# A change to a kernel

A Trainium2 kernel in raw Bass. Each change is traced through the code before it is run; then its result is given, and at the end why.

## The inputs

The reference program's inputs, by name, type and shape:

~~~text
x: float32 [2, 1024, 256]
ctx_1024: float32 [2, 64, 256]
mask_BxSxS2_ik1: int32 [2, 1024, 64]
L0_xattn_Wq: float32 [256, 256]
L0_xattn_bq: float32 [256]
L0_xattn_Wk: float32 [256, 256]
L0_xattn_bk: float32 [256]
L0_xattn_Wv: float32 [256, 256]
L0_xattn_bv: float32 [256]
L0_xattn_Wo: float32 [256, 256]
L0_xattn_bo: float32 [256]
L0_ffn_P_w: float32 [64, 256]
L0_ffn_U1: float32 [12, 64]
L0_ffn_U2: float32 [12, 64]
L0_ffn_U3: float32 [12, 64]
L0_ffn_W1: float32 [12, 256, 256]
L0_ffn_W2: float32 [12, 256, 256]
L0_ffn_b2: float32 [12, 256]
~~~

## The kernel

This version passes the check below. Parts that the changes do not touch are left out, as marked.

~~~python
from contextlib import ExitStack
import concourse.bass as bass
from concourse import mybir
ALU = mybir.AluOpType
ACT = mybir.ActivationFunctionType
AX_X = mybir.AxisListType.X
F32 = mybir.dt.float32
F32R = mybir.dt.float32r
BF16 = mybir.dt.bfloat16
I32 = mybir.dt.int32
U32 = mybir.dt.uint32
P = 128
# ... lines 13 to 15 left out
TOP_K = 3
def xattn_ffn_kernel(nc: bass.Bass, x, mask, ctx_t, wq_t, bq, wk_t, bk, wv_t, bv, wo_t, bo,
                     p_w, u_t, w1_t, w2_t, b2, out):
    BATCH, SEQ, D = x.shape
# ... lines 20 to 22 left out
    C = D // P
    TPB = SEQ // P
    T = BATCH * TPB
    EXPERTS = w1_t.shape[1]
    PAIRS = EXPERTS // 2
    ROUTES = 3 * EXPERTS
# ... lines 29 to 31 left out
    CHUNKS = 2 * PAIRS
    RING = 3
    SCALE = float(DK) ** -0.5
    assert 2 * KEYS == P and C == 2 and EXPERTS % 2 == 0 and CHUNKS == T - 4
# ... lines 36 to 41 stand in the diff
    assert REGION % P == 0 and (REGION // P) * EXPERTS <= 256
    def slot1(t):
        return t if t <= S else 2 * t - S - 1
# ... lines 45 to 47 left out
    HALF = P // 2
    KBD = 7
    V_SET = KBD + 2 * BATCH
    SETUP = V_SET + 2
    ROW = 32
    SUMS = EXPERTS + 1
# ... lines 54 to 61 stand in the diff
        def sem(name):
            return ctx.enter_context(nc.semaphore(name))
        x_all = sb("x_all", [P, T, D])
# ... lines 65 to 75 left out
        u_sb = sb("u_sb", [p_w.shape[0], ROUTES])
        b2_sb = sb("b2_sb", [3 * ROW, D])
        stage = sb("stage", [P, RING, C, 2 * D])
        ident = sb("ident", [P, P])
# ... lines 80 to 144 left out
        before = sb("before", [P, P], BF16)
        ones_b = sb("ones_b", [P, P], BF16)
        picked = sb("picked", [P, EXPERTS], BF16)
        taken = sb("taken", [P, EXPERTS], BF16)
        at_rank = sb("at_rank", [P, EXPERTS, TOP_K])
        h_rows = nc.dram_tensor("h_rows", (ZERO_ROW + P, D), F32)
        y_rows = nc.dram_tensor("y_rows", (BLOCKS * P, D), F32)
# ... lines 152 to 154 left out
        w_all = per_tile[:, base:base + T * 3 * TOP_K].bitcast(F32).rearrange("p (t r k) -> p t r k", t=T, r=3)
        base += T * 3 * TOP_K
        h_row = per_tile[:, base:base + S * TOP_K].rearrange("p (t k) -> p t k", t=S)
        base += S * TOP_K
        y_row = per_tile[:, base:base + S * TOP_K].rearrange("p (t k) -> p t k", t=S)
        flat = lambda w: w[:, :, :].rearrange("p c n -> p (c n)")
        prob_f, prob_tf, s_df, stage_f = flat(prob), flat(prob_t), flat(s_d), stage[:, :, :, :].rearrange("p r c n -> p (r c n)")
        quarter = lambda w, i: w[:, i * D:(i + 1) * D]
# ... lines 163 to 169 stand in the diff
        bt_l = [quarter(kbd_lf, i).rearrange("p (c t) -> p c t", c=C) for i in range(HT)]
        w2_h, w2_l = (w[:, PAIRS:CHUNKS, :, :].rearrange("p n c o -> p (n c o)") for w in (w_h, w_l))
        zero_rows = wo_sb[:, 0, :]
        consts = flat(wv_sb)
        region_of, marks, w_step = (consts[:, i * 16:i * 16 + EXPERTS] for i in range(3))
        lane, lane_row = consts[:, 48:49], consts[:, 49:50]
        row_end, row_count, blocks_of, block_end, region_left, ended = (
# ... lines 177 to 189 stand in the diff
        banks = ctx.enter_context(nc.psum_tensor("banks", [P, 8, 512], F32))
        ps_s = banks[:, 0:2, :].rearrange("p b (h k) -> p (b h) k", k=KEYS)
        ps_pt = banks[:, 2:4, :].rearrange("p b n -> p (b n)").rearrange("p (j t) -> p j t", t=P)
        ps_v = banks[:, 4, 0:HP * 2 * VW]
        ps_x = banks[:, 5, 0:D].rearrange("p (c t) -> p c t", c=C)
        ps_a = banks[:, 6, 0:D].rearrange("p (c t) -> p c t", c=C)
        ps_o = banks[:, 6, 0:D]
        ps_q = banks[:, 7, 0:D].rearrange("p (c t) -> p c t", c=C)
        ps_o_last = banks[:, 7, P:P + D]
        ps_g = banks[:, 6, 0:C * ROUTES].rearrange("p (c r) -> p c r", c=C)
        ps_t = banks[:, 5, 0:D].rearrange("p (c t) -> p c t", c=C)
        ps_c3 = banks[0:3 * ROW, 7, 0:P]
# ... lines 202 to 208 stand in the diff
                                 .to_broadcast([P, 2 * C, HPG, KEYS]),
                                 head_in[:, :].unsqueeze(1).unsqueeze(3).to_broadcast([P, 2 * C, HPG, KEYS]),
                                 ALU.mult).then_inc(signal, 1)
        def place_low_keys(engine, b, signal):
            engine.tensor_tensor(kbd_l[:, b, :, :, :],
# ... lines 214 to 216 left out
        def mask_keys(engine, b, signal):
            engine.wait_ge(mask_in[b], 16)
            engine.tensor_scalar(mask_bias[:, b * TPB:(b + 1) * TPB, :], mask_all[:, b * TPB:(b + 1) * TPB, :],
# ... lines 220 to 260 left out
        xf_copied, xf_hi, xf_lo = sem("xf_copied"), sem("xf_hi"), sem("xf_lo")
# ... lines 262 to 264 left out
        z_copied = sem("z_copied")
        shift2_ready = sem("shift2_ready")
        rank_consts = sem("rank_consts")
        sel_set, rank_done, rank_used, row_set, taken_set = (
# ... lines 269 to 282 stand in the diff
        pair_done = sem("pair_done")
        acc = sem("acc")
# ... lines 285 to 294 left out
        def _(sp):
            sp.dma_start(wk_sb[:, :, :], rows(wk_t)).then_inc(k_in, 16)
            sp.dma_start(x_all[:, 0:1, :], x_dram[0][:, 0:1, :]).then_inc(x_in[0], 16)
            sp.dma_start(wq_sb[:, :, :], rows(wq_t)).then_inc(q_in, 16)
            sp.dma_start(x_all[:, 1:2, :], x_dram[0][:, 1:2, :]).then_inc(x_in[1], 16)
            sp.dma_start(mask_all[:, 0:TPB, :], mask_dram[0]).then_inc(mask_in[0], 16)
            sp.dma_start(wv_sb[:, :, :], rows(wv_t)).then_inc(v_in, 16)
            sp.dma_start(bv_sb[:, :], bv.partition_broadcast(P)).then_inc(bv_in, 16)
            sp.dma_start(bo_sb[:, :], bo.partition_broadcast(P)).then_inc(bo_in, 16)
            sp.dma_start(x_all[:, 2:TPB, :], x_dram[0][:, 2:TPB, :]).then_inc(x_in[2], 16)
            sp.dma_start(wo_sb[:, :, :], rows(wo_t)).then_inc(o_in, 16)
            sp.dma_start(pw_sb[:, :], p_w).then_inc(ffn_in, 16)
            sp.dma_start(u_sb[:, :], u_t).then_inc(ffn_in, 16)
            for i in range(3):
                sp.dma_start(b2_sb[i * ROW:i * ROW + EXPERTS, :], b2).then_inc(ffn_in, 16)
            sp.dma_start(mask_all[:, TPB:T, :], mask_dram[1]).then_inc(mask_in[1], 16)
            sp.dma_start(x_all[:, TPB:T, :], x_dram[1]).then_inc(x_in[3], 16)
            for n in range(CHUNKS):
                layer, pair = n // PAIRS, n % PAIRS
                if n >= RING:
# ... lines 315 to 331 stand in the diff
            for i in range(ZEROS):
                sp.wait_ge(tails_set[i], 16 * EXPERTS // ZEROS + (16 if i == 0 else 0))
# ... lines 334 to 347 stand in the diff
                store(t)
            sp.wait_ge(stored, 16 * T)
        @block.gpsimd
        def _(pool):
            pool.memset(ident[:, :], 0.0).then_inc(consts_set, 1)
# ... lines 353 to 360 left out
            pool.affine_select(out=ident[:, :], in_=ident[:, :], compare_op=ALU.not_equal, fill=1.0, base=0,
# ... lines 362 to 368 left out
            pool.tensor_tensor(head_in[:, :], head_of[:, 0:HPG], head_of[:, HPG:HPC], ALU.add).then_inc(consts_set, 1)
# ... lines 370 to 376 left out
            def inverse_deviation(t):
                pool.wait_ge(stats_ready, t + 1)
                pool.tensor_tensor(var_eps[:, :], mean_var[:, 1:2], eps[:, :], ALU.add).then_inc(var_ready, 1)
                pool.wait_ge(var_ready, t + 1)
                pool.tensor_tensor(rstd[:, :], var_eps[:, :], minus_half[:, :], ALU.pow).then_inc(rstd_ready, 1)
            def inverse_deviation2(t):
                pool.wait_ge(stats2_ready, t + 1)
                pool.tensor_tensor(var_eps2[:, :], mean_var2[:, 1:2], eps[:, :], ALU.add).then_inc(var2_ready, 1)
                pool.wait_ge(var2_ready, t + 1)
                if t >= 2:
                    pool.wait_ge(xf_ready, t)
                pool.tensor_tensor(rstd2[:, :], var_eps2[:, :], minus_half[:, :], ALU.pow).then_inc(rstd2_ready, 1)
                if t >= 2:
                    pool.wait_ge(rstd2_ready, t + 1)
                    pool.tensor_scalar(shift2[:, :], mean_var2[:, 0:1], rstd2[:, 0:1], -1.0,
                                       ALU.mult, ALU.mult).then_inc(shift2_ready, 1)
            def add_output_bias(t):
                pool.wait_ge(xn_ready, t + 1)
                pool.tensor_tensor(x_all[:, t, :], x_all[:, t, :], bo_sb[:, :], ALU.add).then_inc(xb_ready, 1)
# ... lines 396 to 399 left out
            def rank_constants():
                pool.memset(ones_b[:, :], 1.0).then_inc(rank_consts, 1)
                pool.wait_ge(rank_consts, 1)
                pool.affine_select(out=before[:, :], in_=ones_b[:, :], compare_op=ALU.is_gt, fill=0.0, base=0,
                                   pattern=[[1, P]], channel_multiplier=-1).then_inc(rank_consts, 1)
                pool.iota(taken[:, :], pattern=[[REGION // P, EXPERTS]], base=0, channel_multiplier=0,
                          allow_small_or_imprecise_dtypes=True).then_inc(rank_consts, 1)
                pool.wait_ge(setup_dve, SETUP)
                pool.iota(region_of, pattern=[[REGION, EXPERTS]], base=0, channel_multiplier=0,
# ... lines 409 to 412 left out
                          allow_small_or_imprecise_dtypes=True).then_inc(rank_consts, 1)
                pool.iota(lane_row, pattern=[[1, 1]], base=0, channel_multiplier=P,
# ... lines 415 to 420 stand in the diff
            def attention(t):
                inverse_deviation(t)
# ... lines 423 to 469 left out
            def send_h(t):
                pool.wait_ge(row_set, t + 1)
                pool.wait_ge(h_weighed, TOP_K * (t + 1))
# ... lines 473 to 515 stand in the diff
            act.dma_start(bk_sb[:, :], bk).then_inc(ctx_in, 16)
            act.dma_start(bq_sb[:, :], bq).then_inc(bq_in, 16)
            def copy_xt(t):
# ... lines 519 to 521 left out
                nc.scalar.activation(xn_t[:, :, :], ps_x, ACT.Copy).then_inc(xt_copied, 1)
            def q_high(t):
# ... lines 524 to 533 left out
                for group in range(2):
                    r = slice(group * HALF, (group + 1) * HALF)
                    nc.scalar.activation(q_hl[r, :, group, :], q[r, :, :], ACT.Copy).then_inc(q_hi, 1)
                nc.scalar.activation(q_h[:, :, :], q[:, :, :], ACT.Copy).then_inc(q_full, 1)
# ... lines 538 to 542 left out
            def copy_pt(t):
                if later(t, 1):
                    act.wait_ge(pv_done, t)
                for half in range(2):
                    act.wait_ge(pt_done, 2 * t + half + 1)
                    j = half * HP // 2
                    nc.scalar.activation(prob_t[:, j:j + HP // 2, :], ps_pt[:, j:j + HP // 2, :],
                                         ACT.Copy).then_inc(pt_copied, 1)
            def a_high(t):
# ... lines 552 to 554 left out
                nc.scalar.activation(a_h[:, :, :], ps_a, ACT.Copy).then_inc(a_hi, 1)
            def copy_xf(t):
# ... lines 557 to 559 left out
                nc.scalar.activation(xf_t[:, :, :], ps_t, ACT.Copy).then_inc(xf_copied, 1)
                nc.scalar.activation(xf_buffers(t)[0][:, :, :], ps_t, ACT.Copy).then_inc(xf_hi, 1)
            def copy_z(t):
# ... lines 563 to 565 left out
                nc.scalar.activation(z_sb[:, :, :].rearrange("p r e -> p (r e)"), ps_z, ACT.Copy).then_inc(z_copied, 1)
            act.wait_ge(consts_set, 8)
            nc.scalar.activation(ident_b[:, :], ident[:, :], ACT.Copy).then_inc(ident_b_set, 1)
            copy_xt(0)
            act.wait_ge(setup_dve, 3)
            for half in range(2):
                nc.scalar.activation(kt_hh[half * HALF:(half + 1) * HALF, :, 0, :].bitcast(F32R),
                                     kt[0:HALF, :, :], ACT.Copy).then_inc(kt_hh_set, 1)
# ... lines 574 to 580 left out
            nc.scalar.activation(wo_h[:, :, :], wo_sb[:, :, :], ACT.Copy).then_inc(wo_hi, 1)
            act.wait_ge(ffn_in, 80)
            act.wait_ge(consts_set, 12)
            for i in range(3):
                r = slice(i * ROW, i * ROW + EXPERTS)
                nc.scalar.activation(b2_hhl[r, :], b2_sb[r, :], ACT.Copy).then_inc(b2_hi, 1)
# ... lines 587 to 595 left out
            def split_weights(g, r):
                act.wait_ge(w_in[r], g * 16 + 16)
                nc.scalar.activation(w_h[:, g * RING + r, :, :], stage[:, r, :, :], ACT.Copy).then_inc(w_hi, 1)
# ... lines 599 to 620 left out
            def h_high(t):
                act.wait_ge(ht_done, t - S + 1)
                nc.scalar.activation(h_buffers(t)[0][:, :, :], ps_t, ACT.Copy).then_inc(h_hi, 1)
            def copy_c3t(t):
                act.wait_ge(c3t_done, t + 1)
                nc.scalar.activation(c3_t[:, :], ps_c3, ACT.Copy).then_inc(c3t_copied, 1)
            def gelu(t):
# ... lines 628 to 630 left out
                elif t > 0:
                    act.wait_ge(h_weighed, TOP_K * t)
                nc.scalar.activation(h[:, :], h_in[:, :], ACT.Gelu).then_inc(h_ready, 1)
            def weigh_h(t):
                act.wait_ge(h_ready, t + 1)
                if t >= 2:
                    act.wait_ge(h_sent[t % 2], 16 * TOP_K * (t // 2))
# ... lines 638 to 640 left out
            def first_pair(t):
                act.wait_ge(route, ROUTE_STEPS * (t + 1))
                act.wait_ge(acc, SUMS * slot1(t))
                act.wait_ge(pair_done, PAIRS * slot1(t) + 1)
# ... lines 645 to 647 left out
            def normalise2(t):
                act.wait_ge(xft_done, t)
                act.wait_ge(shift2_ready, t - 1)
                nc.scalar.activation(xf[:, :], x_all[:, t, :], ACT.Identity, bias=shift2[:, 0:1],
# ... lines 652 to 661 left out
            def block_high(j):
                act.wait_ge(block_t, j + 1)
                if j >= HT:
                    act.wait_ge(block_done, j - HT + 1)
                nc.scalar.activation(bt_h[j % HT], banks[:, j % HT, 0:D].rearrange("p (c t) -> p c t", c=C),
# ... lines 667 to 675 stand in the diff
            for j in range(BLOCKS):
                if j + 2 < BLOCKS:
# ... lines 678 to 681 left out
            def experts(t, ahead=True):
                first_pair(t + 1)
                if ahead:
                    normalise2(t + 2)
                h_high(t)
                copy_c3t(t)
                gelu(t + 1)
                if ahead:
                    copy_xf(t + 2)
                    copy_z(t + 2)
            experts(S)
# ... lines 693 to 697 left out
        def _(dve):
            def statistics(t, parts, dst, done, ready, waited):
                dve.bn_stats(parts[:, :], x_all[:, t, :]).then_inc(done, 1)
# ... lines 701 to 705 left out
            def stats2(t):
                if t >= 3:
                    dve.wait_ge(shift2_ready, t - 2)
                statistics(t, bn2, mean_var2, bn2_done, stats2_ready, waited2)
# ... lines 710 to 721 left out
            def q_low(t):
# ... lines 723 to 725 left out
                for group in range(2):
                    r = slice(group * HALF, (group + 1) * HALF)
                    other = slice((1 - group) * HALF, (2 - group) * HALF)
# ... lines 729 to 731 left out
            def max_scores(t):
                dve.wait_ge(s_done, t + 1)
                dve.tensor_reduce(s_max[:, :], ps_s, AX_X, ALU.max).then_inc(s_maxed, 1)
# ... lines 735 to 755 left out
            def add_attention(t):
# ... lines 757 to 759 left out
                dve.tensor_tensor(x_all[:, t, :], o, x_all[:, t, :], ALU.add).then_inc(x2_ready, 1)
# ... lines 761 to 770 left out
            for c in range(C):
                dve.tensor_scalar(kt[:, c, :], banks[:, 0, c * P:(c + 1) * P], bk_sb[:, c:c + 1], SCALE,
                                  ALU.add, ALU.mult).then_inc(setup_dve, 1)
# ... lines 774 to 788 left out
            def add_value_bias(b):
                dve.wait_ge(v_done, b + 1)
                for side in range(2):
# ... lines 792 to 794 left out
                    dve.tensor_tensor(v_ext[r, b, :, side * VW:side * VW + DK], v, bias,
                                      ALU.add).then_inc(setup_dve, 1)
# ... lines 797 to 834 left out
            def xf_low(t):
# ... lines 836 to 838 left out
                dve.tensor_tensor(low[:, :, :], ps_t, high[:, :, :].bitcast(F32), ALU.subtract).then_inc(xf_lo, 1)
# ... lines 840 to 843 left out
            def find_top(t):
                n = ROUTE_STEPS * t
                dve.wait_ge(z_copied, t + 1)
# ... lines 847 to 852 left out
                dve.tensor_tensor(top_d[:, :, :], top[:, :, 0:TOP_K],
                                  top[:, :, 0:1].to_broadcast([P, 3, TOP_K]), ALU.subtract).then_inc(route, 1)
                for r in range(3):
                    dve.max_index(top_i[:, r, :], top[:, r, :], z_sb[:, r, :]).then_inc(route, 1)
            def combine_weights(t):
# ... lines 858 to 865 left out
                dve.tensor_reduce(e_sum[:, :], e, AX_X, ALU.add).then_inc(route, 1)
# ... lines 867 to 872 left out
                if t < S:
                    if t > 0:
                        dve.wait_ge(rank_done, t)
                    with nc.allow_low_precision(reason="zeros and ones"):
                        dve.tensor_reduce(picked[:, :], at_e[:, 1, :, :], AX_X, ALU.add).then_inc(sel_set, 1)
# ... lines 878 to 882 left out
                dve.tensor_reduce(c_all[:, t, :, :], w_at_e[:, :, :, :], AX_X, ALU.add).then_inc(route, 1)
            def rows_of(t):
                dve.wait_ge(rank_done, t + 1)
                dve.tensor_tensor(at_rank[:, :, :], at_e[:, 1, :, :],
                                  ps_rank.unsqueeze(2).to_broadcast([P, EXPERTS, TOP_K]), ALU.mult).then_inc(rank_used, 1)
                if t < S - 1:
                    with nc.allow_low_precision(reason="whole numbers up to 256"):
                        dve.tensor_tensor(taken[:, :], taken[:, :], picked[:, :], ALU.add).then_inc(taken_set, 1)
                dve.wait_ge(rank_used, t + 1)
                with nc.allow_low_precision(reason="whole numbers, as integers"):
                    dve.tensor_reduce(h_row[:, t, :], at_rank[:, :, :].rearrange("p e k -> p k e"), AX_X,
                                      ALU.add).then_inc(row_set, 1)
            def sum_pair(slot, pair, weights, sums, added):
                dve.wait_ge(pair_done, PAIRS * slot + pair + 1)
                for e in (2 * pair, 2 * pair + 1):
# ... lines 898 to 904 left out
                    dve.scalar_tensor_tensor(out=sums[e % 2][:, :], in0=product, scalar=weights[:, e:e + 1],
                                             in1=sums[e % 2][:, :], op0=ALU.mult, op1=ALU.add).then_inc(acc, 1)
            def last_sum(slot, sums, dst):
                dve.wait_ge(acc, SUMS * slot + EXPERTS)
                dve.tensor_tensor(dst, sums[0][:, :], sums[1][:, :], ALU.add).then_inc(acc, 1)
            def layer1_pairs(t, pairs, last=True):
                for pair in pairs:
                    if pair == 0:
                        dve.wait_ge(route, ROUTE_STEPS * (t + 1))
                    if pair == 0 and later(t, 1):
                        dve.wait_ge(h_ready, t)
                    sum_pair(slot1(t), pair, c_all[:, t, 0, :], sum1, 0)
                    if pair == PAIRS - 1 and last:
                        last_sum(slot1(t), sum1, h_in[:, :])
            def start_layer2(t):
# ... lines 920 to 922 left out
                dve.tensor_tensor(sum2[0][:, :], ps_y, x_all[:, t, :], ALU.add).then_inc(y_added, 1)
                dve.wait_ge(y_added, t + 1)
            def layer2_pairs(t, pairs):
                for pair in pairs:
                    sum_pair(slot2(t), pair, c_all[:, t, 1, :], sum2, 1)
                    if pair == PAIRS - 1:
                        last_sum(slot2(t), sum2, x_all[:, t, :])
# ... lines 930 to 945 left out
            layer1_pairs(0, range(0, 2))
# ... lines 947 to 949 left out
            layer1_pairs(0, range(2, 3))
            a_low(T - 1)
            layer1_pairs(0, range(3, PAIRS - 1))
            xf_low(1)
            add_attention(T - 1)
            layer1_pairs(0, range(PAIRS - 1, PAIRS))
            stats2(2)
# ... lines 957 to 970 stand in the diff
                dve.tensor_tensor(square, row_count.unsqueeze(2).to_broadcast([P, EXPERTS, EXPERTS]),
                                  marks.unsqueeze(1).to_broadcast([P, EXPERTS, EXPERTS]), ALU.is_gt).then_inc(table, 1)
                dve.wait_ge(table, 4)
                dve.tensor_reduce(blocks_of, square, AX_X, ALU.add).then_inc(table, 1)
                dve.wait_ge(table, 5)
                dve.tensor_tensor(square, up_to, blocks_of.unsqueeze(1).to_broadcast([P, EXPERTS, EXPERTS]),
                                  ALU.mult).then_inc(table, 1)
                dve.tensor_scalar(region_left, blocks_of, float(-P), float(REGION), ALU.mult, ALU.add).then_inc(table, 1)
                dve.wait_ge(table, 6)
                dve.tensor_reduce(block_end, square, AX_X, ALU.add).then_inc(table, 1)
                dve.wait_ge(table, 8)
                dve.tensor_scalar(ended, block_end, lane, None, ALU.is_le).then_inc(table, 1)
                dve.wait_ge(table, 9)
                dve.tensor_tensor(ended_left, ended, region_left, ALU.mult).then_inc(table, 1)
                dve.tensor_tensor(ended_w, ended, w_step, ALU.mult).then_inc(table, 1)
# ... lines 986 to 995 stand in the diff
                    dve.tensor_tensor(past, h_row.rearrange("p t k -> p (t k)").unsqueeze(2)
                                      .to_broadcast([P, n_row, EXPERTS - 1]),
                                      region_of[:, 1:EXPERTS].unsqueeze(1).to_broadcast([P, n_row, EXPERTS - 1]),
                                      ALU.is_ge).then_inc(y_step, 1)
                if step == 1:
                    dve.wait_ge(y_step, 1)
                    dve.wait_ge(table, 7)
                    dve.tensor_tensor(past, past, region_left[:, 0:EXPERTS - 1].unsqueeze(1)
                                      .to_broadcast([P, n_row, EXPERTS - 1]), ALU.mult).then_inc(y_step, 1)
                if step == 2:
                    dve.wait_ge(y_step, 2)
                    dve.tensor_reduce(y_shift, past, AX_X, ALU.add).then_inc(y_step, 1)
                if step == 3:
                    dve.wait_ge(y_step, 3)
# ... lines 1010 to 1031 stand in the diff
                                  bt_h[j % HT].bitcast(F32), ALU.subtract).then_inc(block_lo, 1)
            def add_bias(t):
                dve.wait_ge(y_done, t + 1)
                dve.tensor_tensor(x_all[:, t, :], ps_y, x_all[:, t, :], ALU.add).then_inc(y_added, 1)
            for j in range(BLOCKS):
# ... lines 1037 to 1039 left out
                if j == 5:
                    combine_weights(S + 1)
                if 6 <= j < 10:
# ... lines 1043 to 1054 stand in the diff
                    xf_low(t + 2)
                layer2_pairs(t, range(1, 4))
                if ahead:
# ... lines 1058 to 1071 stand in the diff
                (lh, ll), (rh, rl) = left, right
                terms = [(c, a, b) for c in range(C) for a, b in ((lh, rh), (ll, rh), (lh, rl))]
                for i, (c, a, b) in enumerate(terms):
                    ins = pe.matmul(dst, a(c), b(c), start=(i == 0), stop=(i == len(terms) - 1))
                return ins
            def whole(w):
                return lambda c: w[:, c, :]
            def keys_project(m):
                for c in range(C):
                    ins = pe.matmul(banks[:, 0, m * P:(m + 1) * P], wk_sb[:, c, m * P:(m + 1) * P],
                                    ctx_sb[:, c, :], start=(c == 0), stop=(c == C - 1))
                ins.then_inc(kt_done, 1)
            def values_project(b):
                pe.wait_ge(v_in, 16)
                pe.wait_ge(setup_dve, 1)
                for c in range(C):
                    ins = pe.matmul(banks[:, 2 + b, 0:D], ctx_dup[:, c, b, :, :].rearrange("p s k -> p (s k)"),
# ... lines 1089 to 1144 left out
            def transpose_a(t):
# ... lines 1146 to 1150 left out
                for c in range(C):
                    ins = pe.transpose(ps_a[:, c, :], a_n[:, c * P:(c + 1) * P], ident[:, :])
                ins.then_inc(at_done, 1)
            def output_project(t):
# ... lines 1155 to 1158 left out
                split_product(o, (whole(a_h), whole(a_l)), (whole(wo_h), whole(wo_l))).then_inc(o_done, 1)
            def transpose_xf(t):
                pe.wait_ge(xf_ready, t + 1)
                if t == 0:
# ... lines 1163 to 1170 stand in the diff
                    ins = pe.transpose(ps_t[:, c, :], xf[:, c * P:(c + 1) * P], ident[:, :])
                ins.then_inc(xft_done, 1)
            def logits(t):
                pe.wait_ge(xf_copied, t + 1)
                if t == 1:
# ... lines 1176 to 1183 stand in the diff
                    ins = pe.matmul(ps_z, xf_t[:, c, :], router_w[:, c, :], start=(c == 0), stop=(c == C - 1))
                ins.then_inc(z_done, 1)
            def transpose_h(t):
                pe.wait_ge(h_ready, t + 1)
                pe.wait_ge(xf_lo, min(t + 2, T))
                for c in range(C):
                    ins = pe.transpose(ps_t[:, c, :], h[:, c * P:(c + 1) * P], ident[:, :])
                ins.then_inc(ht_done, 1)
            def transpose_c3(t):
                pe.wait_ge(c3_lo, t + 1)
                if t > 0:
                    pe.wait_ge(y_added, t)
                pe.wait_ge(z_copied, min(max(t, S) + 2, T))
                pe.transpose(ps_c3, c3_hlh[:, :, :].rearrange("p k r -> p (k r)"), ident[:, :]).then_inc(c3t_done, 1)
# ... lines 1198 to 1200 left out
            def expert_pairs(slot, pairs, left, layer):
                for pair in pairs:
                    if slot > 0:
                        pe.wait_ge(acc, SUMS * slot - SUMS + 2 * pair + 2)
                    n = layer * PAIRS + pair
                    split_product(banks[:, BANK[pair], :], left,
                                  (lambda c: w_h[:, n, c, :], lambda c: w_l[:, n, c, :])).then_inc(pair_done, 1)
            def xf_parts(t):
                return [whole(part) for part in xf_buffers(t)]
# ... lines 1210 to 1216 stand in the diff
                else:
                    pe.wait_ge(rank_consts, 10)
                pe.matmul(ps_rank, before[:, :], picked[:, :], start=True, stop=False)
# ... lines 1220 to 1227 stand in the diff
            keys_project(1)
            pe.wait_ge(consts_set, 8)
            transpose_x(0)
# ... lines 1231 to 1276 left out
            pe.wait_ge(w_split, PAIRS)
            pe.wait_ge(s_ready, T)
            pe.wait_ge(xf_lo, 1)
# ... lines 1280 to 1289 left out
            expert_pairs(0, range(5, PAIRS), xf_parts(0), 0)
            output_project(T - 1)
            logits(1)
            rank(0)
            pe.wait_ge(w_split, CHUNKS)
            for t in range(1, S + 1):
                pe.wait_ge(xf_lo, t + 1)
# ... lines 1297 to 1308 stand in the diff
                    pe.wait_ge(acc, SUMS * S + 2 * j + 2)
                else:
                    pe.wait_ge(block_lo, j - HT + 1)
                for c in range(C):
                    ins = pe.transpose(banks[:, j % HT, c * P:(c + 1) * P], h_in_block[j % LOADS][:, c * P:(c + 1) * P],
# ... lines 1314 to 1320 stand in the diff
                else:
                    pe.wait_ge(block_out, j - HT + 1)
# ... lines 1323 to 1332 stand in the diff
                if j % 3 == 2 and 1 <= j // 3 <= S:
                    expert_bias(j // 3 - 1)
                if j % 3 == 1 and 1 <= j // 3 <= S:
                    transpose_c3(j // 3 - 1)
            pe.wait_ge(block_lo, BLOCKS)
            def experts(t, ahead=True):
                pe.wait_ge(xf_lo, t + 2)
                expert_pairs(slot1(t + 1), range(0, 3), xf_parts(t + 1), 0)
                transpose_h(t)
                transpose_c3(t)
                if t == S:
                    pe.wait_ge(block_out, BLOCKS)
                expert_pairs(slot1(t + 1), range(3, PAIRS), xf_parts(t + 1), 0)
                expert_bias(t)
                pe.wait_ge(h_lo, t - S + 1)
                if ahead:
                    transpose_xf(t + 2)
                expert_pairs(slot2(t), range(0, 3), h_parts(t), 1)
                if ahead:
                    logits(t + 2)
                else:
                    transpose_h(t + 1)
                    transpose_c3(t + 1)
                expert_pairs(slot2(t), range(3, PAIRS), h_parts(t), 1)
# ... lines 1357 to 1397 left out
~~~

## The check

Each version is built for the chip and then run in the instruction-level simulator with its race detector on. The run must end, and the outputs must be finite and agree with the reference within bounds. A version can fail by a data race, a semaphore race, a deadlock, NaN or inf, wrong values, a read of memory that it has not written, or a refusal by the build. The simulator fills memory that was never written with NaN and refuses most reads of bytes that still belong to an earlier tile.

## Change 1, to the kernel above

~~~diff
--- before.py
+++ after.py
@@ -36,6 +36,7 @@
     def later(t, n):
         return not isinstance(t, int) or t >= n
     S = 12
+    FETCH_ORDER = [(g + i, k) for g in range(0, S, 2) for k in range(TOP_K) for i in range(2)]
     REGION = (S + 1) * P
     ZERO_ROW = EXPERTS * REGION
     BLOCKS = (S * P * TOP_K + EXPERTS * (P - 1) + EXPERTS - TOP_K) // P
@@ -54,8 +55,9 @@
     BANK = (0, 1, 2, 3, 4, 6)
     ROUTE_TOP, ROUTE_EXP, ROUTE_INDEX, ROUTE_STEPS = 3, 4, 7, 13
     LOADS, STORES, HT, Y_BANK = 8, 4, 3, (3, 4, 6)
+    FETCHES, BATCH_REGS = 12, 24
     ZEROS = 4
-    TABLE = 14
+    TABLE = 15
     with ExitStack() as ctx:
         def sb(name, shape, dt=F32):
             return ctx.enter_context(nc.sbuf_tensor(name, shape, dt))
@@ -163,7 +165,8 @@
         h_w = [[quarter(prob_tf, 0), quarter(prob_tf, 1), quarter(prob_tf, 2)],
                [quarter(prob_tf, 3), quarter(s_df, 2), quarter(s_df, 3)]]
         h_in_block = [quarter(stage_f, i) for i in range(LOADS)]
-        y_block = [quarter(prob_f, i) for i in range(STORES)]
+        y_pair = [w[:, i * 2 * D:(i + 1) * 2 * D] for w, i in ((prob_f, 0), (prob_f, 1), (stage_f, 4), (stage_f, 5))]
+        y_fetched = [quarter(stage_f, i) for i in range(FETCHES)]
         kbd_hf = kbd_hh[:, :, :, :, :, :].rearrange("p b c g h k -> p (b c g h k)")
         kbd_lf = kbd_l[:, :, :, :, :].rearrange("p b c h k -> p (b c h k)")
         bt_h = [quarter(kbd_hf, i).rearrange("p (c t) -> p c t", c=C) for i in range(HT)]
@@ -177,13 +180,15 @@
             consts[:, 64 + i * 16:64 + i * 16 + EXPERTS] for i in range(6))
         ended_left, ended_w = (consts[:, 160 + i * 16:160 + i * 16 + EXPERTS] for i in range(2))
         left = consts[:, 192:193]
+        table_cols = consts[:, 256:256 + 3 * ROW]
         square = flat(wk_sb)[:, 0:EXPERTS * EXPERTS].rearrange("p (a b) -> p a b", a=EXPERTS)
         up_to = flat(wk_sb)[:, 160:160 + EXPERTS * EXPERTS].rearrange("p (a b) -> p a b", a=EXPERTS)
         n_row = S * TOP_K
         past = flat(wq_sb)[:, 0:n_row * (EXPERTS - 1)].rearrange("p (r e) -> p r e", r=n_row)
         y_shift = flat(wq_sb)[:, 448:448 + n_row]
         int_row = bo_sb[:, :].bitcast(I32)
-        end_row, block_row, block_w = int_row[:, 0:EXPERTS], int_row[:, 16:17], int_row[:, 17:18]
+        end_row = int_row[0:1, 0:EXPERTS]
+        table_rows = int_row[0:2, 32:32 + BLOCKS]
         sum2 = [s_d[:, :, :].rearrange("p h k -> p (h k)")[:, i * D:(i + 1) * D] for i in range(2)]
         h_in = xn
         h = xn_t[:, :, :].rearrange("p c t -> p (c t)")
@@ -202,7 +207,7 @@
         ps_y = banks[:, 7, P:P + D]
         ps_z = banks[:, 7, P + D:P + D + ROUTES]
         ps_end = banks[:, 7, P + D + ROUTES:P + D + ROUTES + EXPERTS]
-        ps_rank = banks[:, 5, D:D + EXPERTS]
+        ps_rank = banks[:, 7, P + D + ROUTES + EXPERTS:P + D + ROUTES + 2 * EXPERTS]
         def place_high_keys(engine, b, signal):
             engine.tensor_tensor(kbd_hh[:, b, :, :, :, :].rearrange("p c g h k -> p (c g) h k"),
                                  kt_hh[:, :, :, b * KEYS:(b + 1) * KEYS].rearrange("p c g k -> p (c g) k").unsqueeze(2)
@@ -269,14 +274,15 @@
             sem(n) for n in ("sel_set", "rank_done", "rank_used", "row_set", "taken_set"))
         h_weighed = sem("h_weighed")
         h_sent = [sem(f"h_sent{i}") for i in range(2)]
-        end_done, table = sem("end_done"), sem("table")
+        table, table_t = sem("table"), sem("table_t")
         zeros_set, tails_set = sem("zeros_set"), [sem(f"tails_set{i}") for i in range(ZEROS)]
         block_in = [sem(f"block_in{i}") for i in range(LOADS)]
         block_t, block_hi, block_lo = sem("block_t"), sem("block_hi"), sem("block_lo")
         block_done, block_out = sem("block_done"), sem("block_out")
         y_sent = [sem(f"y_sent{i}") for i in range(STORES)]
         y_step = sem("y_step")
-        y_back = [sem(f"y_back{t}") for t in range(S)]
+        y_back = [sem(f"y_back{i}") for i in range(FETCHES)]
+        y_summed = sem("y_summed")
         c3_hi, c3_lo = sem("c3_hi"), sem("c3_lo")
         c3t_done, c3t_copied = sem("c3t_done"), sem("c3t_copied")
         y_done, y_added = sem("y_done"), sem("y_added")
@@ -315,17 +321,24 @@
                     sp.wait_ge(w_split, n - RING + 1)
                 sp.dma_start(stage[:, n % RING, :, :],
                              w_dram[layer][:, :, pair * 2 * D:(pair + 1) * 2 * D]).then_inc(w_in[n % RING], 16)
+            def values(engine, row, most):
+                return nc.values_load_multi_w_load_instructions(
+                    row, engines=[engine], min_val=0, max_val=most,
+                    skip_runtime_bounds_check_because="the table holds no other values")[1]
             sp.wait_ge(zeros_set, 1)
             sp.dma_start(h_rows[ZERO_ROW:ZERO_ROW + P, :], zero_rows).then_inc(tails_set[0], 16)
             sp.wait_ge(table, 2)
+            ends = values(mybir.EngineType.SP, end_row, ZERO_ROW)
             for e in range(EXPERTS):
-                row = sp.value_load(end_row[0:1, e:e + 1], min_val=e * REGION, max_val=e * REGION + S * P)
-                sp.dma_start(h_rows[bass.ds(row, P), :], zero_rows).then_inc(tails_set[e * ZEROS // EXPERTS], 16)
+                sp.dma_start(h_rows[bass.ds(ends[e], P), :], zero_rows).then_inc(tails_set[e * ZEROS // EXPERTS], 16)
+            first_rows = []
             def load_block(j):
-                row = sp.value_load(block_row[j:j + 1, 0:1], min_val=0, max_val=ZERO_ROW)
+                if j % BATCH_REGS == 0:
+                    last = min(j + BATCH_REGS, BLOCKS)
+                    first_rows.extend(values(mybir.EngineType.SP, table_rows[0:1, j:last], ZERO_ROW))
                 if j >= LOADS:
                     sp.wait_ge(block_t, j - LOADS + 1)
-                sp.dma_start(h_in_block[j % LOADS], h_rows[bass.ds(row, P), :]).then_inc(block_in[j % LOADS], 16)
+                sp.dma_start(h_in_block[j % LOADS], h_rows[bass.ds(first_rows[j], P), :]).then_inc(block_in[j % LOADS], 16)
             sp.wait_ge(table, TABLE)
             for i in range(2):
                 sp.wait_ge(h_sent[i], 16 * TOP_K * S // 2)
@@ -334,14 +347,18 @@
             for j in range(LOADS):
                 load_block(j)
             for j in range(BLOCKS):
-                sp.wait_ge(block_out, j + 1)
-                sp.dma_start(y_rows[j * P:(j + 1) * P, :], y_block[j % STORES]).then_inc(y_sent[j % STORES], 16)
+                if j % 2 or j == BLOCKS - 1:
+                    i, n = j // 2, j % 2 + 1
+                    sp.wait_ge(block_out, j + 1)
+                    sp.dma_start(y_rows[2 * i * P:(2 * i + n) * P, :].rearrange("(b p) d -> p b d", b=n),
+                                 y_pair[i % STORES][:, 0:n * D].rearrange("p (b d) -> p b d", b=n)
+                                 ).then_inc(y_sent[i % STORES], 16)
                 if j + LOADS < BLOCKS:
                     load_block(j + LOADS)
             def store(t):
                 sp.dma_start(out_dram[:, t // TPB, t % TPB, :], x_all[:, t, :]).then_inc(stored, 16)
             for t in range(S):
-                sp.wait_ge(y_back[t], 16 * TOP_K)
+                sp.wait_ge(y_summed, FETCH_ORDER.index((t, TOP_K - 1)) + 1)
                 store(t)
             for t in range(S, T):
                 sp.wait_ge(acc, SUMS * slot2(t) + SUMS)
@@ -415,6 +432,7 @@
                           allow_small_or_imprecise_dtypes=True).then_inc(rank_consts, 1)
                 pool.memset(w_step, float(2 * C * D - D)).then_inc(rank_consts, 1)
                 pool.memset(zero_rows, 0.0).then_inc(zeros_set, 1)
+                pool.memset(table_cols, 0.0).then_inc(zeros_set, 1)
                 pool.wait_ge(rank_consts, 8)
                 pool.memset(marks[:, 0:1], -1.0).then_inc(rank_consts, 1)
                 pool.memset(w_step[:, 0:EXPERTS:2], float(D)).then_inc(rank_consts, 1)
@@ -473,43 +491,46 @@
                 for k in range(TOP_K):
                     pool.indirect_dma_start(out=h_rows[:, :], out_offset=bass.IndirectOffsetOnAxis(h_row[:, t, k:k + 1], 0),
                                             in_=h_w[t % 2][k], in_offset=None).then_inc(h_sent[t % 2], 16)
-            def fetch_y(t, k):
-                if k > 0:
-                    pool.wait_ge(y_back[t], 16 * k)
-                else:
-                    pool.wait_ge(y_added, t + 1)
-                pool.indirect_dma_start(out=x_all[:, t, :], out_offset=None, in_=y_rows[:, :],
-                                        in_offset=bass.IndirectOffsetOnAxis(y_row[:, t, k:k + 1], 0),
-                                        compute_op=ALU.add).then_inc(y_back[t], 16)
+            def fetch_y(i):
+                t, k = FETCH_ORDER[i]
+                if i >= FETCHES:
+                    pool.wait_ge(y_summed, i - FETCHES + 1)
+                pool.indirect_dma_start(out=y_fetched[i % FETCHES], out_offset=None, in_=y_rows[:, :],
+                                        in_offset=bass.IndirectOffsetOnAxis(y_row[:, t, k:k + 1], 0)
+                                        ).then_inc(y_back[i % FETCHES], 16)
             exponentials(0)
             inverse_deviation2(1)
+            inverse_deviation2(2)
             exponentials(1)
-            inverse_deviation2(2)
             for t in range(1, S + 1):
-                send_h(t - 1)
                 if t < S:
                     inverse_deviation2(t + 2)
                     exponentials(t + 1)
+                send_h(t - 1)
             exponentials(S + 1)
             for t in range(S + 1):
                 split_c3(t)
             inverse_deviation2(S + 2)
-            fetches = [(g + i, k) for g in range(0, S, 4) for k in range(TOP_K) for i in range(4)]
             pool.wait_ge(y_step, 4)
+            pool.wait_ge(block_t, BLOCKS)
             for i in range(STORES):
-                pool.wait_ge(y_sent[i], 16 * len(range(i, BLOCKS, STORES)))
-            for t, k in fetches[0:8]:
-                fetch_y(t, k)
+                pool.wait_ge(y_sent[i], 16 * len(range(i, (BLOCKS + 1) // 2, STORES)))
+            for i in range(8):
+                fetch_y(i)
             split_c3(S + 1)
             exponentials(S + 2)
+            for i in range(8, 10):
+                fetch_y(i)
             inverse_deviation2(S + 3)
-            for t, k in fetches[8:20]:
-                fetch_y(t, k)
+            for i in range(10, 20):
+                fetch_y(i)
             exponentials(S + 3)
             split_c3(S + 2)
-            for t, k in fetches[20:]:
-                fetch_y(t, k)
+            for i in range(20, 26):
+                fetch_y(i)
             split_c3(S + 3)
+            for i in range(26, len(FETCH_ORDER)):
+                fetch_y(i)
         @block.scalar
         def _(act):
             act.dma_start(ctx_sb[:, :, :], rows(ctx_t)).then_inc(ctx_in, 16)
@@ -667,9 +688,10 @@
                                      ACT.Copy).then_inc(block_hi, 1)
             def block_copy(j):
                 act.wait_ge(block_done, j + 1)
-                if j >= STORES:
-                    act.wait_ge(y_sent[j % STORES], 16 * (j // STORES))
-                nc.scalar.activation(y_block[j % STORES], banks[:, Y_BANK[j % HT], 0:D], ACT.Copy).then_inc(block_out, 1)
+                i = j // 2
+                if i >= STORES:
+                    act.wait_ge(y_sent[i % STORES], 16 * (i // STORES))
+                nc.scalar.activation(quarter(y_pair[i % STORES], j % 2), banks[:, Y_BANK[j % HT], 0:D], ACT.Copy).then_inc(block_out, 1)
             gelu(S)
             block_high(0)
             block_high(1)
@@ -957,14 +979,15 @@
             find_top(1)
             rows_of(0)
             combine_weights(1)
+            stats2(3)
             def table_ends():
                 dve.wait_ge(rank_consts, 10)
                 dve.tensor_tensor(up_to, iota_e[:, :].unsqueeze(2).to_broadcast([P, EXPERTS, EXPERTS]),
                                   iota_e[:, :].unsqueeze(1).to_broadcast([P, EXPERTS, EXPERTS]), ALU.is_ge)
-                dve.wait_ge(end_done, 1)
+                dve.wait_ge(rank_done, S)
                 dve.tensor_copy(row_end, ps_end).then_inc(table, 1)
                 dve.wait_ge(table, 1)
-                dve.tensor_copy(end_row, row_end).then_inc(table, 1)
+                dve.tensor_copy(end_row, row_end[0:1, :]).then_inc(table, 1)
                 dve.tensor_tensor(row_count, row_end, region_of, ALU.subtract).then_inc(table, 1)
             def table_blocks():
                 dve.wait_ge(table, 3)
@@ -986,10 +1009,13 @@
                 dve.wait_ge(table, 10)
                 dve.tensor_reduce(left, ended_left, AX_X, ALU.add).then_inc(table, 1)
                 dve.wait_ge(table, 11)
-                with nc.allow_low_precision(reason="whole numbers, as integers"):
-                    dve.tensor_reduce(block_w, ended_w[:, 0:EXPERTS - 1], AX_X, ALU.add).then_inc(table, 1)
+                dve.wait_ge(zeros_set, 2)
+                dve.tensor_reduce(table_cols[:, 1:2], ended_w[:, 0:EXPERTS - 1], AX_X, ALU.add).then_inc(table, 1)
                 dve.wait_ge(table, 12)
-                dve.tensor_scalar(block_row, left, lane_row, float(ZERO_ROW), ALU.add, ALU.min).then_inc(table, 1)
+                dve.tensor_scalar(table_cols[:, 0:1], left, lane_row, float(ZERO_ROW), ALU.add, ALU.min).then_inc(table, 1)
+            def table_as_rows():
+                dve.wait_ge(table_t, 1)
+                dve.tensor_copy(table_rows, banks[0:2, 7, 0:BLOCKS]).then_inc(table, 1)
             def rows_of_y(step):
                 if step == 0:
                     dve.wait_ge(row_set, S)
@@ -1010,22 +1036,23 @@
                     dve.tensor_tensor(y_row.rearrange("p t k -> p (t k)"), h_row.rearrange("p t k -> p (t k)"), y_shift,
                                       ALU.subtract).then_inc(y_step, 1)
             for t in range(1, S + 1):
+                if t == S:
+                    table_blocks()
                 layer1_pairs(t, range(1, 2))
                 xf_low(t + 1)
-                layer1_pairs(t, range(2, 3))
-                if t < S:
-                    stats2(t + 2)
-                else:
-                    table_blocks()
-                layer1_pairs(t, range(3, 4))
+                layer1_pairs(t, range(2, 4))
                 if t < S:
                     find_top(t + 1)
+                else:
+                    table_as_rows()
                 layer1_pairs(t, range(4, PAIRS))
                 if t < S:
                     rows_of(t)
                     if t == S - 1:
                         table_ends()
                     combine_weights(t + 1)
+                    if t < S - 1:
+                        stats2(t + 3)
             def block_low(j):
                 dve.wait_ge(block_hi, j + 1)
                 dve.tensor_tensor(bt_l[j % HT], banks[:, j % HT, 0:D].rearrange("p (c t) -> p c t", c=C),
@@ -1043,12 +1070,21 @@
                     rows_of_y(j - 6)
                 if j % 3 == 1 and 2 <= j // 3 <= S + 1:
                     add_bias(j // 3 - 2)
-            def experts(t, ahead=True):
+            def add_y(first, last):
+                for i in range(first, last):
+                    t, k = FETCH_ORDER[i]
+                    if k > 0:
+                        dve.wait_ge(y_summed, FETCH_ORDER.index((t, k - 1)) + 1)
+                    dve.wait_ge(y_back[i % FETCHES], 16 * (i // FETCHES) + 16)
+                    dve.tensor_tensor(x_all[:, t, :], x_all[:, t, :], y_fetched[i % FETCHES], ALU.add).then_inc(y_summed, 1)
+            def experts(t, y, ahead=True):
                 if ahead:
                     stats2(t + 2)
                 layer1_pairs(t + 1, range(1, 3))
                 h_low(t)
-                layer1_pairs(t + 1, range(3, PAIRS))
+                layer1_pairs(t + 1, range(3, 5))
+                add_y(y[0], y[1])
+                layer1_pairs(t + 1, range(5, PAIRS))
                 start_layer2(t)
                 layer2_pairs(t, range(0, 1))
                 if ahead:
@@ -1058,14 +1094,17 @@
                     find_top(t + 2)
                 else:
                     h_low(t + 1)
+                add_y(y[1], y[2])
                 layer2_pairs(t, range(4, PAIRS))
                 if ahead:
                     combine_weights(t + 2)
-            experts(S)
-            experts(S + 1)
-            experts(S + 2, ahead=False)
+            experts(S, (0, 0, 2))
+            experts(S + 1, (2, 9, 12))
+            experts(S + 2, (12, 20, 27), ahead=False)
             start_layer2(T - 1)
-            layer2_pairs(T - 1, range(PAIRS))
+            layer2_pairs(T - 1, range(4))
+            add_y(27, S * TOP_K)
+            layer2_pairs(T - 1, range(4, PAIRS))
         @block.tensor
         def _(pe):
             def split_product(dst, left, right):
@@ -1163,8 +1202,6 @@
                     pe.wait_ge(xt_copied, T)
                 else:
                     pe.wait_ge(xf_lo, t)
-                if 2 <= t <= S + 1:
-                    pe.wait_ge(rank_used, t - 1)
                 if t > S + 1:
                     pe.wait_ge(h_lo, t - S - 1)
                 for c in range(C):
@@ -1176,8 +1213,10 @@
                     pe.wait_ge(x2_ready, T)
                 if t > 0:
                     pe.wait_ge(z_copied, t)
+                if 2 <= t <= S:
+                    pe.wait_ge(rank_used, t - 1)
                 if t == S + 1:
-                    pe.wait_ge(table, 1)
+                    pe.wait_ge(table, TABLE)
                 if t > S + 1:
                     pe.wait_ge(y_added, t - 1)
                 for c in range(C):
@@ -1210,7 +1249,7 @@
             def h_parts(t):
                 return [whole(part) for part in h_buffers(t)]
             def rank(t):
-                pe.wait_ge(xf_lo, t + 2)
+                pe.wait_ge(z_copied, t + 2)
                 pe.wait_ge(sel_set, t + 1)
                 if t > 0:
                     pe.wait_ge(taken_set, t)
@@ -1220,8 +1259,14 @@
                 pe.matmul(ps_rank, ones_b[:, :], taken[:, :], start=False, stop=True).then_inc(rank_done, 1)
             def row_ends():
                 pe.wait_ge(z_copied, S + 1)
+                pe.wait_ge(sel_set, S)
+                pe.wait_ge(taken_set, S - 1)
+                pe.wait_ge(rank_used, S - 1)
                 pe.matmul(ps_end, ones_b[:, :], picked[:, :], start=True, stop=False)
-                pe.matmul(ps_end, ones_b[:, :], taken[:, :], start=False, stop=True).then_inc(end_done, 1)
+                pe.matmul(ps_end, ones_b[:, :], taken[:, :], start=False, stop=True)
+            def transpose_table():
+                pe.wait_ge(table, TABLE - 1)
+                pe.transpose(ps_c3, table_cols, ident[:, :]).then_inc(table_t, 1)
             pe.wait_ge(k_in, 16)
             pe.wait_ge(ctx_in, 32)
             keys_project(0)
@@ -1297,12 +1342,17 @@
                 expert_pairs(slot1(t), range(0, 2), xf_parts(t), 0)
                 transpose_xf(t + 1)
                 expert_pairs(slot1(t), range(2, 4), xf_parts(t), 0)
-                logits(t + 1)
+                if t == S:
+                    transpose_table()
+                else:
+                    logits(t + 1)
                 expert_pairs(slot1(t), range(4, PAIRS), xf_parts(t), 0)
+                if t == S - 1:
+                    row_ends()
                 if t < S:
                     rank(t)
-                if t == S - 1:
-                    row_ends()
+                else:
+                    logits(S + 1)
             def transpose_block(j):
                 pe.wait_ge(block_in[j % LOADS], 16 * (j // LOADS) + 16)
                 if j < HT:
@@ -1314,7 +1364,7 @@
                                        ident[:, :])
                 ins.then_inc(block_t, 1)
             def multiply_block(j):
-                start = pe.value_load(block_w[j:j + 1, 0:1], min_val=0, max_val=(PAIRS - 1) * 2 * C * D + D)
+                start = first_weights[j]
                 pe.wait_ge(block_lo, j + 1)
                 if j < HT:
                     pe.wait_ge(acc, SUMS * S + 2 * (j + HT) + 2)
@@ -1323,10 +1373,20 @@
                 part = lambda w: lambda c: w[:, bass.ds(start + c * 2 * D, D)]
                 split_product(banks[:, Y_BANK[j % HT], 0:D], (lambda c: bt_h[j % HT][:, c, :], lambda c: bt_l[j % HT][:, c, :]),
                               (part(w2_h), part(w2_l))).then_inc(block_done, 1)
+            def load_weight_places(j):
+                last = min(j + BATCH_REGS, BLOCKS)
+                first_weights.extend(nc.values_load_multi_w_load_instructions(
+                    table_rows[1:2, j:last], engines=[mybir.EngineType.PE], min_val=0,
+                    max_val=(PAIRS - 1) * 2 * C * D + D,
+                    skip_runtime_bounds_check_because="the table holds no other values")[1])
+            first_weights = []
             pe.wait_ge(table, TABLE)
+            load_weight_places(0)
             transpose_block(0)
             transpose_block(1)
             for j in range(BLOCKS):
+                if j == BATCH_REGS - 4:
+                    load_weight_places(BATCH_REGS)
                 if j + 2 < BLOCKS:
                     transpose_block(j + 2)
                 multiply_block(j)
~~~

### Trace

1. Hunks in order, with sizes from the constants: PAIRS=6 (from `BANK`), EXPERTS=12, D=256, C=2, CHUNKS=12 so T=16, BLOCKS=6141//128=47.
 - `FETCH_ORDER`: 36 (tile, rank) entries, tiles in twos.
 - `FETCHES`, `BATCH_REGS`, `TABLE`=15.
 - `y_pair` (prob_f and the last third of stage), `y_fetched` (12 quarters of stage).
 - `table_cols` in wv_sb, one-row `end_row`, two-row `table_rows` in bo_sb.
 - `ps_rank` moves from bank 5 to bank 7.
 - `end_done` goes; `table_t`, 12 `y_back`, `y_summed` come.
 - SP: multi-value register loads, paired y stores, output stores on `y_summed`.
 - GpSimd: memset of `table_cols`, reordered first loop, fetches without accumulate.
 - ACT: `block_copy` into pairs.
 - DVE: `stats2` earlier, table moved, `table_as_rows`, `add_y`.
 - PE: waits for the moved bank, `row_ends` before the last `rank`, `transpose_table`, batched register loads.

2. Is the `table` count right? `table_ends` gives 3. `table_blocks` gives square 4, blocks_of 5, square and region_left 6 and 7, block_end 8, ended 9, ended_left and ended_w 10 and 11, left 12, column 1 at 13, column 0 at 14. `table_as_rows` gives 15. PE waits `TABLE - 1` = 14 before the transpose and the readers wait 15. The counts agree.

3. Table data. `table_cols` is consts 256:352 inside 512 columns; the other consts views end at 193. GpSimd zeroes it after `setup_dve, SETUP`, so wv_sb has been used. DVE waits `zeros_set, 2` before writing columns 1 and 0. The transpose reads [128, 96] and writes `ps_c3`, [96, 128] in bank 7, so all 96 source columns are finite. DVE reads `banks[0:2, 7, 0:BLOCKS]`: row 0 holds the first rows, row 1 the weight places, matching SP's `table_rows[0:1, ...]` and PE's `[1:2, ...]`. The largest values, 19968 and 5376, are exact in fp32. `end_row` occupies columns 0 to 11 and `table_rows` 32 to 78 of bo_sb's 256.

4. Bank 7 now holds c3 0:128, y 128:384, z 384:420, end 420:432, rank 432:444, under 512. The Trainium skill's PSUM page says ACT and DVE reads and PE writes in one bank and quadrant collide even at different columns, so each pair needs a semaphore.
 - ACT `copy_z(t+1)` against `rank(t)`: `pe.wait_ge(z_copied, t + 2)`.
 - DVE's read of rank t-2 against `logits(t)`: `rank_used, t - 1` for t=2..12. For t=2, logits runs in loop trip 1 after rank(0), and 1 is the right count. At t=12 it is 11, rank(10).
 - DVE's read of rank 11 and of `ps_end` against `transpose_table`: `table` 14 follows both on DVE.
 - DVE's read of the table against logits(13): `table, TABLE`.
 - Logits(13) against the later `transpose_c3(0)`: `z_copied` 14.
 Bank 5 loses its rank reader, so the removed `rank_used` wait in `transpose_xf` has nothing left to protect.

5. Does `row_ends` before rank(11) lose data? It waits `sel_set` 12, `taken_set` 11, `rank_used` 11. `picked` is written last by combine_weights(11), `taken` last by rows_of(10). The start of rank(11) clears written bits of the bank, not data, and the end group is already complete. DVE waits `rank_done, S`. That increment sits on a later matmul; the TensorE page says matmuls complete in program order, so `ps_end` has landed.

6. Does trip t=12 deadlock? DVE: table_blocks needs only step 5. Then pairs 1 to 3, then `table_t`. PE: pairs 0 to 3 wait for slot 11 sums, then transpose_table, pairs 4 and 5, logits(13) after table 15. DVE's pairs 4 and 5 follow table_as_rows. No wait points backwards. The omitted ACT lines between first_pair and block_high are not visible; logits(13) coming later delays `copy_z(13)`, and nothing printed that PE needs for pairs 4 and 5 stands behind it.

7. GpSimd's first loop: does `exponentials(t+1)` before `send_h(t-1)` close a cycle? ACT's `weigh_h(t-1)` waits for sends of t-3, issued in trip t-2, already passed. `inverse_deviation2(t+2)` needs stats2(t+2), now issued by DVE at the end of trip t-1 after combine_weights(t), which needs exponentials(t) from GpSimd trip t-1, ahead of its send. For the start, stats2(2) precedes find_top(1), so inverse_deviation2(2) before exponentials(1) is served. stats2(3) waits `shift2_ready` 1, from inverse_deviation2(2). DVE runs stats2 2, 3, 4..13, then 14 and 15 in `experts`: no gap.

8. Paired y stores. Pair i is sent when j is odd, or at j=46 with one block; 24 pairs, six per `y_sent`. `block_copy(8)` has i=4 and waits `y_sent[0]` 16, the store of blocks 0 and 1. `len(range(i, 24, 4))` is 6: the final wait is 96 each, matched. `y_pair[2]` and `[3]` are stage quarters 8 to 11; h_in_block uses 0 to 7, so they are disjoint. Stage slot 2's weights were split before PE's `w_split, CHUNKS`, which precedes `block_done`. SP waits block_out 2 before load_block(9); PE reaches blocks 0 and 1 with the first eight loads, so it moves.

9. Fetch buffers overlay all of stage. GpSimd waits `block_t, BLOCKS` (all h_in_block reads) and every `y_sent` (all y_pair reads). Fetch i≥12 waits `y_summed, i - 11`, the sum that read that slot. `y_back[i % 12]` reaches 16, 32, 48; only one fetch per semaphore is in flight.

10. x_all in `add_y`: the first sum for a tile has no explicit wait on add_bias. The DVE page warns that the drain does not make same-engine read-after-write safe. Here add_y(0, 0) is empty in experts(12), and start_layer2(12) has `dve.wait_ge(y_added, t + 1)`, 13, which covers tiles 0 to 11. For k>0 the wait is the index of (t, k-1) plus 1, two places earlier. SP's store waits for the k=2 sum: y_summed 5 for t=0.

11. Cross waits of fetches and sums.
 - experts(12) sums 0 and 1 from fetches 0 to 7. exponentials(14) needs find_top(14), which DVE runs before those sums.
 - experts(13) sums 2..8; fetch 8 comes before inverse_deviation2(15), whose stats2(15) opens experts(13). Sums 9..11 need 10 and 11, which have no slot wait.
 - Fetch 19 needs y_summed 8, given by 2..8. exponentials(15) follows it and precedes what combine_weights(15) needs.
 - experts(14) sums 12..19 from fetches already issued; fetch 25 needs 14, met. Sums 20..26 need fetch 26, after split_c3(15), which depends on combine_weights(15) and, by the printed calls, c3 transposes PE reaches without those sums. PE's transpose_c3(15) waits for split_c3(15), which stands after fetch 25 only.
 - Fetches 27..35 need up to 24, met by 20..26.
 No cycle.

12. Register loads. SP loads 12 ends, then 24, then 23 values, each batch after the last use of the one before; PE loads its second batch at j=20 while values 20..23 are still wanted. The previous code made as many loads, one at a time. How many registers may be held at once is not stated by the Trainium skill; this is an open point. Ranges 0..ZERO_ROW with P rows fit `h_rows`, which has ZERO_ROW+P. Batch 2 is loaded before index 24 is used on both engines.

13. Every traced order closes. The riskiest new access is `ps_rank` in bank 7 beside z and the table, closed by `pe.wait_ge(rank_used, t - 1)`, `z_copied, t + 2` and `table, TABLE`. The remaining risks are register supply at the build and the omitted ACT order. The forecast is a pass.

Verdict before the run: it passes the check (chance of passing: 77 in 100).

### Result

The version passed the check. It also gave the right result on a Trainium2 chip.

## Why change 1 passed

A near version deadlocked:

~~~text
DeadlockException: Deadlock detected!
simulate(): machine quiescent with 6 timeline(s) still parked — deadlock:
  Core 0: PL waits for DVE, DVE waits for PE, PE waits for PL.
  The program has branches, so an instruction said to be still to come may never run.
  Core 0: PL is stuck at I-1293 (RegisterMove, just before kernel.py:498): y_summed (Sem219) is 20 and must be >= 21. DVE I-3871 (TensorTensor, kernel.py:1077) would add 1, but comes 5 instructions after I-3863, where DVE is stuck; 15 more instructions would add to it.
[cut]
~~~

From that version to this one:

~~~diff
--- before.py
+++ after.py
@@ -527,7 +527,9 @@
             exponentials(S + 3)
             split_c3(S + 2)
-            for i in range(20, len(FETCH_ORDER)):
+            for i in range(20, 26):
                 fetch_y(i)
             split_c3(S + 3)
+            for i in range(26, len(FETCH_ORDER)):
+                fetch_y(i)
         @block.scalar
         def _(act):
~~~

The near version broke the order of GpSimd's last fetches against `split_c3(S + 3)`. From fetch 12 on, fetch i reuses a buffer and waits `pool.wait_ge(y_summed, i - FETCHES + 1)`, so fetch 32 needs 21, which sum 20 supplies. DVE runs sum 20 in `experts(S + 2, (12, 20, 27), ahead=False)`, after `layer2_pairs(t, range(1, 4))`. Pair 3 there comes from PE's `expert_pairs(slot2(t), range(3, PAIRS), h_parts(t), 1)`, which PE issues only after `transpose_c3(t + 1)`. That transpose waits `c3_lo` for the split of tile 15.

The near version placed fetches 20 to 35 before that split. Its message shows PL stopped with `y_summed` at 20, needing 21; that is fetch 32. DVE waits for PE, likely at pair 3 or the steps just after it, and PE waits for PL, likely at `c3_lo`.

The passing version stops at `for i in range(20, 26):`. Fetch 25 needs only 14, which the sums up to 19 give, so the split runs, PE and DVE go on, and sums 20 to 26 raise `y_summed` to 27. Fetch 35 needs 24. The rule comes from the code: an in-order queue must not wait on a sum that needs work behind it in that queue.

The trace in hindsight. The forecast was right. Step 11 decided it: it put `split_c3(15)` after fetch 25 "only" and found "No cycle", the ordering whose loss stopped the near version. 

The result settles step 12's doubt about registers: the build accepted the batched loads. Step 6 left ACT's omitted lines open, and the simulator run met no deadlock there; the chip run gave the right result too. Step 13 named `ps_rank` in bank 7 as the riskiest access; its waits hold, but the shown failure lay in the fetch order instead.

To carry over. When buffer-recycling waits are added to an in-order queue that also feeds other engines, compute the largest count each wait needs and check that the engine supplying it does not depend on work placed later in the same queue.
